# A change to a kernel

A Trainium2 kernel in raw Bass. Each change is traced through the code before it is run; then its result is given, and at the end why.

## The inputs

From the reference program:

~~~python
kernel_name = 'mk_adaln_d1_jaxref_r2_370ba4'
~~~

The reference program's inputs, by name, type and shape:

~~~text
L0_attn_x: float32 [8, 2048, 512]
L0_attn_time_decay: float32 [512]
L0_attn_time_first: float32 [512]
L0_attn_Wk: float32 [512, 512]
L0_attn_Wv: float32 [512, 512]
L0_attn_Wr: float32 [512, 512]
L0_attn_Wo: float32 [512, 512]
L0_attn_ln_gamma: float32 [512]
L0_attn_ln_beta: float32 [512]
L0_ffn_router_w0: float32 [512, 32]
L0_ffn_wg0: float32 [32, 512, 256]
L0_ffn_wu0: float32 [32, 512, 256]
L0_ffn_wd0: float32 [32, 256, 512]
L0_ffn_router_w1: float32 [512, 32]
L0_ffn_wg1: float32 [32, 512, 256]
L0_ffn_wu1: float32 [32, 512, 256]
L0_ffn_wd1: float32 [32, 256, 512]
L0_c: float32 [8, 512]
L0_wmod: float32 [512, 3072]
~~~

## The kernel

This version passes the check below. Parts that the changes do not touch are left out, as marked.

~~~python
from contextlib import ExitStack
import concourse.bass as bass
import concourse.mybir as mybir
P = 128
F32 = mybir.dt.float32
F32R = mybir.dt.float32r
BF16 = mybir.dt.bfloat16
U32 = mybir.dt.uint32
ALU = mybir.AluOpType
ACT = mybir.ActivationFunctionType
AX_X = mybir.AxisListType.X
EPS = 1e-5
TT = 512
TJ = TT // P
BANK = 512
NBANK = 8
CA1, SA, CB1, SB, GA, GBH = range(6)
PROJ = ((0, 1, 2), (8, 9, 10), (11, 12, 13), (18, 20, 21))
OUTP, RANK, BACKT, LOGIT, FRONTT = 3, 7, 14, 19, 22
GROUPS = 26
def wait(eng, sem, value):
    if isinstance(value, int) and value <= 0:
        return
    eng.wait_ge(sem, value)
def gate(eng, *waits):
    waits = [(sem, value if isinstance(value, int) else eng.to_reg(value)) for sem, value in waits]
    if not isinstance(waits[0][1], int):
        eng.wait_ge(waits[0][0], 1)
    for sem, value in waits:
        wait(eng, sem, value)
def cnt(b, s, per, k):
    if isinstance(b, int):
        return (4 * b + s) * per + k
    return b * (4 * per) + (s * per + k)
def dcnt(b, s, k=1):
    q = 16 * k
# ... lines 37 to 64 stand in the diff
    KC = C // P
    STEPS = N // TT
    SPB = T // TT
    G, E = 2, rw.shape[1] // 2
    GE = G * E
    H = 256
    WROW = KC * 2 * H + (H // P) * C
    ROWS = GE * N // P
    TILES = 2 * N // P + E
# ... lines 74 to 80 stand in the diff
    list_d = nc.dram_tensor("list_d", ((ROWS + 1) * P, 2), F32, kind="Internal").ap()
    wsp_d = nc.dram_tensor("wsp_d", (GE * P, 2 * WROW), F32, kind="Internal").ap()
    with ExitStack() as whole:
        ident = whole.enter_context(nc.sbuf_tensor("ident", [P, P], F32))
        ps = whole.enter_context(nc.psum_tensor("ps", [P, NBANK, BANK], F32))
# ... lines 86 to 90 left out
def stage_a(nc, L):
    B, KC, GE, E, G, C = L["B"], L["KC"], L["GE"], L["E"], L["G"], L["C"]
    N, wex, out = L["N"], L["wex"], L["out"]
    ps, ident, base, first_entry = L["ps"], L["ident"], L["base"], L["first_entry"]
    xf, mod_d, h2g_d, list_d, wsp_d = L["xf"], L["mod_d"], L["h2g_d"], L["list_d"], L["wsp_d"]
    ROWS = L["ROWS"]
    R = TJ * G
    with ExitStack() as ctx:
        def sb(name, shape, dt=F32):
            return ctx.enter_context(nc.sbuf_tensor(name, shape, dt))
        def sem(name):
            return nc.alloc_semaphore(name)
        xin = sb("xin", [P, 4, TJ, C])
        hb = sb("hb", [P, TJ, C])
# ... lines 105 to 107 left out
        wTh = sb("wTh", [P, 3, KC, C], F32R)
        wTl = sb("wTl", [P, 3, KC, C], F32R)
        woh = sb("woh", [P, KC, C], F32R)
        wol = sb("wol", [P, KC, C], F32R)
# ... lines 112 to 117 left out
        kv = sb("kv", [P, TT])
        wk = sb("wk", [P, TT])
        aa = sb("aa", [P, 2, TT])
# ... lines 121 to 128 stand in the diff
        lgt = sb("lgt", [P, R, E])
        m8 = sb("m8", [P, R, 8])
        i8 = sb("i8", [P, R, 8], U32)
# ... lines 132 to 140 left out
        mod = sb("mod", [P, 5, C])
# ... lines 142 to 150 left out
        half = sb("half", [P, TJ])
        stf, mvf, vaf, rsf = sb("stf", [P, TJ, 6]), sb("mvf", [P, TJ, 2]), sb("vaf", [P, TJ]), sb("rsf", [P, TJ])
        nmg = sb("nmg", [P, TJ])
        stg, mvg, vag, rsg = sb("stg", [P, TJ, 6]), sb("mvg", [P, TJ, 2]), sb("vag", [P, TJ]), sb("rsg", [P, TJ])
        stb, mvb, vab, rsb = sb("stb", [P, TJ, 6]), sb("mvb", [P, TJ, 2]), sb("vab", [P, TJ]), sb("rsb", [P, TJ])
        setup(nc, L, locals())
        x_in = [sem(f"x_in{i}") for i in range(4)]
# ... lines 158 to 164 stand in the diff
        logit_done = sem("logit_done")
        frontT_done = sem("frontT_done")
        out_done = sem("out_done")
# ... lines 168 to 174 left out
        stg_hi = sem("stg_hi")
# ... lines 176 to 180 left out
        h_half, h_ready = sem("h_half"), sem("h_ready")
# ... lines 182 to 194 left out
        wo_scaled, stg_lo = sem("wo_scaled"), sem("stg_lo")
        def bank(s, q):
            return ps[:, (s * GROUPS + q) % NBANK, :]
# ... lines 198 to 202 left out
        def bank_free(pe, b, s, q):
            at = s * GROUPS + q - NBANK
            while isinstance(b, int) and at > -GROUPS and not worked(4 * b + at // GROUPS, at % GROUPS):
                at -= NBANK
            s0, q0 = at // GROUPS, at % GROUPS
# ... lines 208 to 223 left out
        def _(sp):
            def load_x(b, s):
                row = (b * (4 * TT) + s * TT) if s < 4 else ((b + 1) % B) * (4 * TT) + (s - 4) * TT
                gate(sp, (x1_out, cnt(b, s - 4, 16, 16)), (h2_half, cnt(b, s - 4, 4, 4)))
                sp.dma_start(xin[:, s % 4], xf[bass.ds(row, TT), :].rearrange("(j p) c -> p j c", p=P)
                             ).then_inc(x_in[s % 4], 16)
            def store_x1(b, s):
                wait(sp, x1_ready, cnt(b, s, 4, 4))
                row = b * (4 * TT) + s * TT
                sp.dma_start(out[bass.ds(row, TT), :].rearrange("(j p) c -> p j c", p=P), xin[:, s % 4]
                             ).then_inc(x1_out, 16)
            def store_h2(b, s):
                wait(sp, h2_ready, cnt(b, s, 4, 4))
                row = b * (4 * TT) + s * TT
                sp.dma_start(h2g_d[bass.ds(row, TT), 0:C].rearrange("(j p) c -> p j c", p=P), h2[:]
                             ).then_inc(h2_out, 16)
            def spread_gate(b):
                sp.dma_start(h2g_d[bass.ds(b * (4 * TT), 4 * TT), C:2 * C],
                             mod_d[bass.ds(b, 1), GBH * C:(GBH + 1) * C].to_broadcast([4 * TT, C])
                             ).then_inc(gb_out, 16)
            def load_mod(b, first, n, sem_):
                sp.dma_start(mod[:, first:first + n, :].rearrange("p r c -> p (r c)"),
# ... lines 246 to 299 stand in the diff
            load_mod(0, CA1, 2, modf_in)
            load_x(0, 1)
            load_mod(0, CB1, 2, modb_in)
            load_mod(0, GA, 1, ga_in)
            stage_in(0, 0)
            stage_in(0, 1)
            rows = list_d[0:ROWS * P, :].rearrange("(p a n) c -> p a (n c)", p=P, n=8 * P)
            pattern = h2T[:].rearrange("p k t -> p (k t)")
            sp.dma_start(rows, pattern.unsqueeze(1).to_broadcast([P, ROWS // (8 * P), 8 * P * 2])).then_inc(listed, 16)
# ... lines 309 to 311 left out
            for at in (N, N + P):
                for half in range(2):
                    sp.dma_start(h2g_d[at:at + P, half * C:(half + 1) * C], zero).then_inc(zeroed, 16)
                sp.dma_start(out[at:at + P, :], zero).then_inc(zeroed, 16)
# ... lines 316 to 320 left out
            store_x1(B, -1)
            store_h2(B, -1)
            stage_out(B - 1, JOBS - 1)
# ... lines 324 to 337 stand in the diff
                nc.tensor.matmul(o, lh, rh, start=first, stop=False)
                nc.tensor.matmul(o, lh, rl, start=False, stop=False)
                return nc.tensor.matmul(o, ll, rh, start=False, stop=last)
# ... lines 341 to 373 left out
                        last = nc.tensor.transpose(bank(s, FRONTT + k)[:, j * P:(j + 1) * P],
                                                   hb[:, j, k * P:(k + 1) * P], ident[:])
                    last.then_inc(frontT_done, 1)
# ... lines 377 to 383 stand in the diff
                    for k in range(KC):
                        last = split3(bank(s, OUTP + j), sTh[:, k, t], sTl[:, k, t],
                                      woh[:, k, :], wol[:, k, :], k == 0, k == KC - 1)
# ... lines 387 to 426 left out
        def _(act):
# ... lines 428 to 436 left out
                                     bias=bias[:, 2, dc:dc + 1]).then_inc(r_sig, 1)
            def hi(b, s, dc):
                act.wait_ge(s_ready, cnt(b, s, 4, dc + 1))
# ... lines 440 to 455 stand in the diff
                wait(act, w_ready, cnt(b, s - 1, 2, 2))
                nc.scalar.activation(e2[:], d2[:], ACT.Exp).then_inc(exped, 1)
                for r in range(R):
                    nc.scalar.activation(lgt[:, r, :], lgt[:, r, :], ACT.Exp, bias=nm[:, r:r + 1],
                                         accum_out=den[:, r:r + 1]).then_inc(exped, 1)
            def turned(b, s):
                for k in range(KC):
# ... lines 463 to 466 left out
                    nc.scalar.copy(h2T[:, k, :], bank(s, BACKT + k)).then_inc(h2T_copied, 1)
            def logits(b, s):
# ... lines 469 to 471 left out
                nc.scalar.copy(lgt[:].rearrange("p r e -> p (r e)"), bank(s, LOGIT)[:, 0:R * E]).then_inc(lg_copied, 1)
# ... lines 473 to 477 left out
            def front(b, s):
                for k in range(KC):
                    act.wait_ge(frontT_done, cnt(b, s + 1, 4, k + 1))
                    wait(act, proj_done, cnt(b, s, 12, 12))
# ... lines 482 to 513 stand in the diff
                step(0, s, True)
            with act.Fori(1, B) as b:
                for s in range(4):
                    step(b, s, False)
# ... lines 518 to 522 left out
        def _(pool):
            def rstd(var_sem, var, per_done, rs, done, b, s):
                pool.wait_ge(var_sem, cnt(b, s, 1, 1))
                wait(pool, per_done, cnt(b, s - 1, 4, 4))
                nc.gpsimd.tensor_tensor(rs[:], var[:], half[:], ALU.pow).then_inc(done, 1)
            def receive(b, s, dc):
                pool.wait_ge(wkv_ready, cnt(b, s, 4, dc + 1))
                pool.wait_ge(r_sig, cnt(b, s, 4, dc + 1))
# ... lines 531 to 550 stand in the diff
                nc.gpsimd.tensor_tensor(sTl[:, dc, :], sg[:, dc % 2, :], sTh[:, dc, :].bitcast(F32),
                                        ALU.subtract).then_inc(s_split, 1)
            def scatter(b, s, first, last):
                if first == 0:
                    if isinstance(b, int) and b == 0 and s == 0:
                        pool.wait_ge(listed, 32)
                    gate(pool, (slot_ready, cnt(b, s, 1, 1)), (w_ready, cnt(b, s, 2, 2)), (id_ready, cnt(b, s, 1, 1)))
                for i in range(first, last):
                    nc.gpsimd.indirect_dma_start(
                        out=list_d, out_offset=bass.IndirectOffsetOnAxis(ap=sidx[:, s % 2, i:i + 1], axis=0),
# ... lines 561 to 598 stand in the diff
                step(0, s, True)
            with pool.Fori(1, B) as b:
                for s in range(4):
                    step(b, s, False)
            rstd(b_var, vab, h2_ready, rsb, b_rstd, B, -1)
            scatter(B, -2, 0, 16)
            scatter(B, -1, 0, 16)
# ... lines 606 to 608 left out
        def _(dve):
            V = nc.vector
            def norm_front(b, s, part):
                u = s % 4
                if part == 0:
# ... lines 614 to 617 left out
                    for j in range(TJ):
                        gate(dve, (f_stats, cnt(b, s, 4, j + 1)),
# ... lines 620 to 624 left out
                elif part == 1:
                    if s % 4 == 0:
                        row = b + s // 4
                        dve.wait_ge(modf_in, 16 * (row + 1) if isinstance(b, int) else b * 16 + (s // 4 + 1) * 16)
                    wait(dve, frontT_done, cnt(b, s - 1, 4, 4))
                    for j in range(TJ):
                        V.scalar_tensor_tensor(out=hb[:, j, :], in0=xin[:, u, j, :], scalar=mvf[:, j, 0:1],
                                               in1=mod[:, CA1, :], op0=ALU.subtract, op1=ALU.mult).then_inc(h_half, 1)
                elif part == 2:
                    dve.wait_ge(f_rstd, cnt(b, s, 1, 1))
                    for j in range(TJ):
                        dve.wait_ge(h_half, cnt(b, s, 4, j + 1))
                        V.scalar_tensor_tensor(out=hb[:, j, :], in0=hb[:, j, :], scalar=rsf[:, j:j + 1],
                                               in1=mod[:, SA, :], op0=ALU.mult, op1=ALU.add).then_inc(h_ready, 1)
                    for j in range(TJ):
                        dve.wait_ge(h_ready, cnt(b, s, 4, j + 1))
                        wait(dve, g_aggr, cnt(b, s - 1, 4, 4))
                        V.bn_stats(stg[:, j, :], hb[:, j, :]).then_inc(g_stats, 1)
                    for j in range(TJ):
                        gate(dve, (g_stats, cnt(b, s, 4, j + 1)),
                             (g_var, cnt(b, s - 1, 1, 1)), (g_nm, cnt(b, s - 1, 1, 1)))
                        V.bn_aggr(mvg[:, j, :], stg[:, j, :]).then_inc(g_aggr, 1)
# ... lines 647 to 649 left out
                else:
                    dve.wait_ge(g_rstd, cnt(b, s, 1, 1))
                    wait(dve, z_ready, cnt(b, s - 1, 4, 4))
                    V.scalar_tensor_tensor(out=nmg[:], in0=mvg[:, :, 0], scalar=-1.0, in1=rsg[:],
                                           op0=ALU.mult, op1=ALU.mult).then_inc(g_nm, 1)
            def split_x(b, s):
                for k in range(KC):
                    dve.wait_ge(x_hi, cnt(b, s + 1, 4, k + 1))
                    V.tensor_tensor(xTl[:, k, :], bank(s, FRONTT + k), xTh[:, k, :].bitcast(F32),
                                    ALU.subtract).then_inc(x_split, 1)
            def chunk(b, s, dc):
# ... lines 661 to 664 left out
                V.scalar_tensor_tensor(out=kv[:], in0=bank(s, PROJ[dc][1]), scalar=bias[:, 1, dc:dc + 1],
                                       in1=kb[:], op0=ALU.add, op1=ALU.mult).then_inc(kv_ready, 1)
# ... lines 667 to 674 left out
                V.scalar_tensor_tensor(out=wk[:], in0=kv[:], scalar=gs[:, dc, s:s + 1],
                                       in1=pw[:, dc, :], op0=ALU.mult, op1=ALU.mult).then_inc(wk_ready, 1)
                dve.wait_ge(wk_ready, cnt(b, s, 4, dc + 1))
                dve.wait_ge(carry, cnt(b, s, 4, dc + 1))
                V.tensor_tensor_scan(cs[:, 1:TT + 1], ones[:, 0:1].to_broadcast([P, TT]), wk[:],
                                     cs[:, 0:1], ALU.mult, ALU.add).then_inc(scan, 1)
# ... lines 681 to 683 left out
                V.scalar_tensor_tensor(out=aa[:, u, :], in0=kv[:], scalar=tfc[:, dc:dc + 1],
                                       in1=cs[:, 0:TT], op0=ALU.mult, op1=ALU.add).then_inc(wkv_ready, 1)
            def residual(b, s):
# ... lines 687 to 694 left out
                for j in range(TJ):
                    gate(dve, (b_stats, cnt(b, s, 4, j + 1)),
# ... lines 697 to 701 left out
            def modulate(b, s):
# ... lines 703 to 706 left out
                for j in range(TJ):
                    V.scalar_tensor_tensor(out=h2[:, j, :], in0=xin[:, s % 4, j, :], scalar=mvb[:, j, 0:1],
                                           in1=mod[:, CB1, :], op0=ALU.subtract, op1=ALU.mult).then_inc(h2_half, 1)
                dve.wait_ge(b_rstd, cnt(b, s, 1, 1))
                for j in range(TJ):
                    dve.wait_ge(h2_half, cnt(b, s, 4, j + 1))
                    V.scalar_tensor_tensor(out=h2[:, j, :], in0=h2[:, j, :], scalar=rsb[:, j:j + 1],
                                           in1=mod[:, SB, :], op0=ALU.mult, op1=ALU.add).then_inc(h2_ready, 1)
            def topk(b, s):
                for r in range(R):
                    if r == 0:
                        gate(dve, (lg_copied, cnt(b, s, 1, 1)),
                             (top_idx, cnt(b, s - 1, 8, 8)), (top_kept, cnt(b, s - 1, 2, 2)))
                    V.max(m8[:, r, :], lgt[:, r, :]).then_inc(top_max, 1)
                for r in range(R):
                    gate(dve, (top_max, cnt(b, s, 8, r + 1)), (idx_f, cnt(b, s - 1, 1, 1)))
                    V.max_index(i8[:, r, :], m8[:, r, :], lgt[:, r, :]).then_inc(top_idx, 1)
                wait(dve, exped, cnt(b, s - 1, 9, 9))
                V.tensor_scalar(nm[:], m8[:, :, 0], -1.0, None, ALU.mult).then_inc(top_kept, 1)
                V.tensor_tensor(d2[:], m8[:, :, 1], m8[:, :, 0], ALU.subtract).then_inc(top_kept, 1)
# ... lines 727 to 733 left out
                V.tensor_tensor(hit[:], iota[:].unsqueeze(1).unsqueeze(1).to_broadcast([P, 2, R, E]),
                                ixf[:].rearrange("p r k -> p k r").unsqueeze(3).to_broadcast([P, 2, R, E]),
# ... lines 736 to 740 left out
            def place(b, s):
# ... lines 742 to 746 left out
                V.tensor_tensor(qq[:], o[:, 0:TJ * GE].rearrange("p (j e) -> p j e", j=TJ),
                                base[:].unsqueeze(1).to_broadcast([P, TJ, GE]), ALU.add).then_inc(rank_read, 1)
# ... lines 749 to 751 left out
                V.tensor_tensor(hit[:].rearrange("p k r e -> p k (r e)"), hit[:].rearrange("p k r e -> p k (r e)"),
                                qq[:].rearrange("p j e -> p (j e)").unsqueeze(1).to_broadcast([P, 2, R * E]),
                                ALU.mult).then_inc(at_hit, 1)
# ... lines 755 to 762 left out
                V.tensor_tensor(wv[:, :, 1], e2[:], wv[:, :, 0], ALU.mult).then_inc(w_ready, 1)
# ... lines 764 to 784 left out
            for part in range(4):
                norm_front(0, 0, part)
# ... lines 787 to 799 left out
def setup(nc, L, A):
    B, KC, C, E, GE = L["B"], L["KC"], L["C"], L["E"], L["GE"]
# ... lines 802 to 805 left out
     oneb, bias, tdc, tfc, gmc, btc, half, hit, h2T, pairs, mod, aa, sg) = (A[n] for n in names)
# ... lines 807 to 814 left out
    with ExitStack() as ctx:
        def sem(name):
            return nc.alloc_semaphore(name)
# ... lines 818 to 827 left out
        def _(sp):
            for i, t in enumerate((tdc, tfc, gmc, btc)):
                sp.dma_start(t[:], L["vec"][i]).then_inc(small_in, 16)
            sp.dma_start(aa[:, 0, 0:KC * B], L["cT"]).then_inc(small_in, 16)
            for w in range(3):
                sp.dma_start(raw[w], L["wkvr"][w].rearrange("(k p) d -> p k d", p=P)).then_inc(raw_in[w], 16)
# ... lines 834 to 838 left out
            sp.dma_start(rws[:], L["rw"].rearrange("(k p) e -> p k e", p=P)).then_inc(rw_in, 16)
            for i, r in enumerate(ORDER):
                sp.wait_ge(row_done, i + 1)
                sp.dma_start(L["mod_d"][:, r * C:(r + 1) * C], mrow[i]).then_inc(mod_out, 16)
# ... lines 843 to 870 left out
        def _(act):
# ... lines 872 to 875 left out
            for w in range(3):
                act.wait_ge(scaled, KC * (w + 1))
                nc.scalar.copy(wTh[:, w], raw[w]).then_inc(hi, 1)
        @block.tensor
        def _(pe):
            for w in range(3):
# ... lines 882 to 884 left out
                for dc in range(KC):
                    for k in range(KC):
                        at = w * KC + dc
                        last = nc.tensor.matmul(ps[:, 6, at:at + 1], raw[w][:, k, dc * P:(dc + 1) * P],
# ... lines 889 to 898 left out
        def _(dve):
# ... lines 900 to 906 left out
            V.tensor_tensor(csil, cin, csig, ALU.mult).then_inc(silu, 1)
            for w in range(3):
                dve.wait_ge(raw_in[w], 16)
                dve.wait_ge(biased, w + 1)
                for k in range(KC):
                    V.tensor_scalar(raw[w][:, k, :], raw[w][:, k, :], gmc[:, k:k + 1], None,
                                    ALU.mult).then_inc(scaled, 1)
            V.tensor_copy(bias[:].rearrange("p w k -> p (w k)"), ps[:, 6, 0:3 * KC])
            for w in range(3):
                dve.wait_ge(hi, w + 1)
                V.tensor_tensor(wTl[:, w], raw[w], wTh[:, w].bitcast(F32), ALU.subtract)
# ... lines 918 to 921 left out
            while m < TT:
                V.tensor_tensor(pw[:, :, m:2 * m], pw[:, :, 0:m], tdn.unsqueeze(2).to_broadcast([P, KC, m]),
                                ALU.mult).then_inc(chain, 1)
                n[0] += 1
                dve.wait_ge(chain, n[0])
                link(V.tensor_tensor(tdn, tdn, tdn, ALU.mult))
                m *= 2
            for i in range(3):
                link(V.tensor_tensor(gs[:, :, i + 1:i + 2], gs[:, :, i:i + 1], tdn.unsqueeze(2), ALU.mult))
            for i, r in enumerate(ORDER):
# ... lines 932 to 937 left out
                else:
                    sign, size = kv[0:B, :], wk[0:B, :]
                    link(V.tensor_scalar(size, p, -1.0, None, ALU.mult))
                    link(V.tensor_tensor(size, size, p, ALU.max))
                    link(V.tensor_scalar(size, size, 0.25, 0.5 if r == GBH else 1.0, ALU.max, ALU.mult))
                    link(V.tensor_scalar(sign, p, 0.0, 2.0, ALU.is_ge, ALU.mult))
                    V.scalar_tensor_tensor(out=mrow[i], in0=sign, scalar=-1.0, in1=size, op0=ALU.add,
                                           op1=ALU.mult).then_inc(row_done, 1)
                    dve.wait_ge(row_done, i + 1)
def stage_c(nc, L):
    KC, C, H, N, E, GE, G, B = L["KC"], L["C"], L["H"], L["N"], L["E"], L["GE"], L["G"], L["B"]
    ROWS, TILES, SLOTS, COLS = L["ROWS"], L["TILES"], L["SLOTS"], L["COLS"]
    ps, ident, base, first_entry = L["ps"], L["ident"], L["base"], L["first_entry"]
    h2g_d, list_d, wsp_d, wex, out = L["h2g_d"], L["list_d"], L["wsp_d"], L["wex"][1], L["out"]
# ... lines 952 to 954 left out
    RING = 8
    NIT = SLOTS // 8
    PER = TILES // W
    with ExitStack() as ctx:
        def sb(name, shape, dt=F32):
            return ctx.enter_context(nc.sbuf_tensor(f"c_{name}", shape, dt))
        def sem(name):
            return ctx.enter_context(nc.semaphore(f"c_{name}"))
# ... lines 963 to 979 left out
        over = sb("over", [P, COLS])
        row = sb("row", [P, COLS])
# ... lines 982 to 988 left out
        before = sb("before", [1, COLS * P])
        odd = sb("odd", [P, COLS * P])
        must = sb("must", [1, COLS * P], U32)
        wt = sb("wt", [P, W, 2 * KC * 2 * H + 2 * HC * C], F32R)
        xg = sb("xg", [P, RING, 2 * C])
# ... lines 994 to 999 left out
        yo = sb("yo", [P, 4, C])
        wc = sb("wc", [P, 4])
        stg = sb("stg", [P, 3, 1024])
        sgh = sb("sgh", [P, 3, 1024], F32R)
        numbered, chain, listed, l_in = sem("numbered"), sem("chain"), sem("listed"), sem("l_in")
        t_done, t_idx, t_ws, t_exp = sem("t_done"), sem("t_idx"), sem("t_ws"), sem("t_exp")
        w_gu, w_d = ([sem(f"{n}{u}") for u in range(W)] for n in ("w_gu", "w_d"))
        x_in = [sem(f"x_in{r}") for r in range(RING)]
        xT_done, gu_done, hT_done, y_done = sem("xT_done"), sem("gu_done"), sem("hT_done"), sem("y_done")
        x_hi, x_lo, silu, h_ready, h_hi, h_lo = (sem(n) for n in ("x_hi", "x_lo", "silu", "h_ready", "h_hi", "h_lo"))
        wc_ready, y_ready, added = sem("wc_ready"), sem("y_ready"), [sem("added0"), sem("added1")]
        t_max, t_must = sem("t_max"), sem("t_must")
        stg_hi, stg_lo = sem("stg_hi"), sem("stg_lo")
        stg_in, stg_out = ([sem(f"{n}{k}") for k in range(3)] for n in ("stg_in", "stg_out"))
# ... lines 1014 to 1017 left out
        def job(it, k, per=1):
# ... lines 1019 to 1021 left out
        def _(sp):
            def expert(n):
                return sp.value_load(eord[0:1, bass.ds(n, 1)], min_val=0, max_val=GE - 1)
            def weights(it, s):
# ... lines 1026 to 1028 left out
                loads = ((w_gu[u], gu_done, 0, GU), (w_d[u], y_done, GU, GU + 2 * HC * C))
                if isinstance(n, int) and n < W:
                    for sem_, _, a, z in loads:
                        sp.dma_start(wt[:, u, a:z].bitcast(F32), wsp_d[bass.ds(e * P, P), a:z]).then_inc(sem_, 16)
                    return
                for sem_, used, a, z in loads:
                    gate(sp, (used, cp(it, s - W)))
                    old = expert(n - W)
                    with sp.If_ne(sp.to_reg(e), sp.to_reg(old)):
                        sp.dma_start(wt[:, u, a:z].bitcast(F32), wsp_d[bass.ds(e * P, P), a:z]).then_inc(sem_, 16)
                    with sp.Else():
                        sp.sem_inc(sem_, 16)
            def turn(it):
                for s in range(8):
                    weights(it, s)
            sp.wait_ge(t_exp, 1)
            turn(0)
            with sp.Fori(1, E) as it:
                turn(it)
            for k in range(3):
                sp.wait_ge(stg_out[k], E * 32)
            with sp.Fori(E, NIT) as it:
                turn(it)
            for u in range(W):
                sp.wait_ge(w_gu[u], 16 * (SLOTS // W))
                sp.wait_ge(w_d[u], 16 * (SLOTS // W))
        @block.gpsimd
        def _(pool):
            def gather(n):
                nc.gpsimd.indirect_dma_start(
                    out=xg[:, n % RING, :], out_offset=None, in_=h2g_d,
                    in_offset=bass.IndirectOffsetOnAxis(ap=idx[:, n:n + 1], axis=0)).then_inc(x_in[n % RING], 16)
# ... lines 1061 to 1070 left out
                    in_offset=bass.IndirectOffsetOnAxis(ap=rowu[:, c:c + 1], axis=0)).then_inc(l_in, 16)
            pool.wait_ge(t_idx, 1)
            for n in range(RING):
# ... lines 1074 to 1079 stand in the diff
                    pool.wait_ge(added[(n - 1) % 2], need)
                elif n > 0:
                    pool.wait_ge(added[(n - 1) % 2], 16)
                if n > 1:
                    pool.wait_ge(added[n % 2], 16 * (n // 2))
# ... lines 1085 to 1092 stand in the diff
        def _(pe):
            def split3(o, lh, ll, rh, rl, first, last):
                nc.tensor.matmul(o, lh, rh, start=first, stop=False)
                nc.tensor.matmul(o, lh, rl, start=False, stop=False)
                return nc.tensor.matmul(o, ll, rh, start=False, stop=last)
            def turn_x(it, s):
                r = s % RING
                pe.wait_ge(x_in[r], rnd(it, s, RING))
# ... lines 1101 to 1105 left out
            def gate_up(it, s):
# ... lines 1107 to 1109 left out
                wait(pe, h_ready, cp(it, s - 2))
# ... lines 1111 to 1114 left out
            def turn_h(it, s):
                v = s % 2
                pe.wait_ge(h_ready, cp(it, s))
# ... lines 1118 to 1121 left out
            def down(it, s):
# ... lines 1123 to 1125 left out
                wait(pe, y_ready, cp(it, s - 2))
                for q in range(HC):
                    hi, lo = (wt[:, u, a + q * C:a + (q + 1) * C] for a in (GU, GU + HC * C))
                    last = split3(ps[:, 6 + v, :], hTh[:, v, q, :], hTl[:, v, q, :], hi, lo, q == 0, q == HC - 1)
                last.then_inc(y_done, 1)
            def turn(it, first=False, final=False):
                for s in range(8):
                    gate_up(it, s)
                    if not (first and s == 0):
                        down(it, s - 1) if s else down(it - 1, 7)
                    if not (final and s >= 6):
                        turn_x(it, s + 2)
                    turn_h(it, s)
# ... lines 1139 to 1157 left out
            turn(0, first=True)
            with pe.Fori(1, NIT - 1) as it:
                turn(it)
            turn(NIT - 1, final=True)
            down(NIT - 1, 7)
        @block.scalar
        def _(act):
            def swish(it, s):
                act.wait_ge(gu_done, cp(it, s))
                wait(act, h_ready, cp(it, s - 2))
                nc.scalar.activation(sil[:, s % 2, :], ps[:, s % 2, 0:H], ACT.Silu).then_inc(silu, 1)
            def xhi(it, s):
                act.wait_ge(xT_done, cp(it, s))
                wait(act, gu_done, cp(it, s - 2))
                nc.scalar.copy(xh[:, s % 2].rearrange("p k t -> p (k t)"), ps[:, 4 + s % 2, :]).then_inc(x_hi, 1)
            def hhi(it, s):
                act.wait_ge(hT_done, cp(it, s))
                wait(act, y_done, cp(it, s - 2))
                nc.scalar.copy(hTh[:, s % 2].rearrange("p q t -> p (q t)"), ps[:, 2 + s % 2, 0:H]).then_inc(h_hi, 1)
            def weight(it, s):
                wait(act, y_ready, cp(it, s - 4))
                nc.scalar.copy(wc[:, s % 4:s % 4 + 1], ws[:, bass.ds(it * 8 + s, 1)]).then_inc(wc_ready, 1)
            def split_in(it, k):
                rows = bass.ds(it * P, P)
                wait(act, stg_out[k], it * 32)
                act.dma_start(stg[:, k], wex[rows, k * 1024:(k + 1) * 1024]).then_inc(stg_in[k], 16)
            def split_hi(it, k):
                act.wait_ge(stg_in[k], it * 16 + 16)
                nc.scalar.copy(sgh[:, k], stg[:, k]).then_inc(stg_hi, 1)
            def split_out(it, k):
                rows = bass.ds(it * P + E * P, P)
                act.wait_ge(stg_lo, job(it, k))
                for col, tile in zip(PARTS[k], (sgh[:, k].bitcast(F32), stg[:, k])):
                    act.dma_start(wsp_d[rows, col:col + 1024], tile).then_inc(stg_out[k], 16)
            def turn(it, splitting=False, first=False, final=False):
                for s in range(8):
                    swish(it, s)
                    if not (final and s >= 6):
                        xhi(it, s + 2)
                    hhi(it, s)
                    weight(it, s)
                    if splitting:
                        if s in (0, 3, 6):
                            split_hi(it, s // 3)
                        if s in (1, 4, 7):
                            split_out(it, s // 3)
                        if s == 2 and not first:
                            split_in(it, 2)
                        if s in (4, 7) and not (isinstance(it, int) and it == E - 1):
                            split_in(it + 1, s // 3 - 1)
# ... lines 1208 to 1212 left out
            turn(0, splitting=True, first=True)
            with act.Fori(1, E - 1) as it:
                turn(it, splitting=True)
            turn(E - 1, splitting=True)
            with act.Fori(E, NIT - 1) as it:
                turn(it)
            turn(NIT - 1, final=True)
        @block.vector
        def _(dve):
# ... lines 1222 to 1227 left out
            def find_lists():
                V.memset(ones[:], 1.0)
                link(V.tensor_tensor(tiles[:], base[:], first_entry[:], ALU.subtract))
# ... lines 1231 to 1237 left out
                for g in range(G):
                    last = V.tensor_tensor_scan(cum[:, g * E:(g + 1) * E], ones[:, 0:1].to_broadcast([P, E]),
                                                tiles[:, g * E:(g + 1) * E], start[:, g:g + 1], ALU.mult, ALU.add)
                dve.wait_ge(numbered, 1)
                link(V.tensor_scalar(sgrp[:], slot[:], 1.0 * TILES, None, ALU.is_ge))
                link(V.tensor_scalar(sg288[:], sgrp[:], 1.0 * TILES, None, ALU.mult))
                V.tensor_scalar(lim[:], sgrp[:], 1.0 * E, E - 1.0, ALU.mult, ALU.add)
                link(V.tensor_tensor(loc[:], slot[:], sg288[:], ALU.subtract))
# ... lines 1246 to 1249 left out
                link(V.scalar_tensor_tensor(out=place[:], in0=lane[:], scalar=1.0 * PER, in1=deep[:],
                                            op0=ALU.mult, op1=ALU.add))
                cumb = cum[:].unsqueeze(1).to_broadcast([P, COLS, GE])
                link(V.tensor_tensor(past[:], cumb, place[:].unsqueeze(2).to_broadcast([P, COLS, GE]), ALU.is_le))
                V.tensor_reduce(eidx[:], past[:], AX_X, ALU.add)
                link(V.tensor_tensor(ended[:], past[:], cumb, ALU.mult))
# ... lines 1256 to 1258 left out
                link(V.tensor_tensor(began[:], place[:], began[:], ALU.subtract))
                link(V.scalar_tensor_tensor(out=row[:], in0=eidx[:], scalar=1.0 * (N // P), in1=began[:],
                                            op0=ALU.mult, op1=ALU.add))
                link(V.scalar_tensor_tensor(out=row[:], in0=over[:], scalar=2.0 * ROWS, in1=row[:],
                                            op0=ALU.mult, op1=ALU.add))
                link(V.tensor_scalar(row[:], row[:], 1.0 * ROWS, None, ALU.min))
                V.tensor_tensor(eidx[:], eidx[:], lim[:], ALU.min)
                V.tensor_copy(rowu[:], row[:]).then_inc(listed, 1)
            def keep_lists():
# ... lines 1268 to 1270 left out
                link(V.scalar_tensor_tensor(out=cand[:], in0=lists[:, :, :, 0], scalar=1.0 * N, in1=lists[:, :, :, 0],
                                            op0=ALU.is_lt, op1=ALU.mult))
# ... lines 1273 to 1275 left out
                link(V.scalar_tensor_tensor(out=odd[:], in0=flat(0), scalar=1.0 * N, in1=odd[:],
                                            op0=ALU.is_ge, op1=ALU.mult))
# ... lines 1278 to 1292 left out
                link(V.tensor_tensor(meet[:, 0, 0:n1], meet[:, 0, 0:n1], meet[:, 1, 0:n1], ALU.mult))
                dve.wait_ge(numbered, 2)
                V.scalar_tensor_tensor(out=must[:, 0:n1], in0=meet[:, 0, 0:n1], scalar=16.0, in1=before[:, 0:n1],
                                       op0=ALU.mult, op1=ALU.add).then_inc(t_must, 1)
            def hidden(it, s):
# ... lines 1298 to 1300 left out
                V.tensor_tensor(hh[:, v, :], ps[:, v, H:2 * H], sil[:, v, :], ALU.mult).then_inc(h_ready, 1)
            def xlo(it, s):
                dve.wait_ge(x_hi, cp(it, s))
                V.tensor_tensor(xl[:, s % 2].rearrange("p k t -> p (k t)"), ps[:, 4 + s % 2, :],
                                xh[:, s % 2].rearrange("p k t -> p (k t)").bitcast(F32), ALU.subtract).then_inc(x_lo, 1)
            def hlo(it, s):
                dve.wait_ge(h_hi, cp(it, s))
                V.tensor_tensor(hTl[:, s % 2].rearrange("p q t -> p (q t)"), ps[:, 2 + s % 2, 0:H],
                                hTh[:, s % 2].rearrange("p q t -> p (q t)").bitcast(F32), ALU.subtract).then_inc(h_lo, 1)
            def weigh(it, s):
# ... lines 1311 to 1313 left out
                V.scalar_tensor_tensor(out=yo[:, s % 4, :], in0=ps[:, 6 + s % 2, :], scalar=wc[:, s % 4:s % 4 + 1],
                                       in1=xg[:, s % RING, C:2 * C], op0=ALU.mult, op1=ALU.mult).then_inc(y_ready, 1)
            def stage_lo(it, k):
                dve.wait_ge(stg_hi, job(it, k))
                V.tensor_tensor(stg[:, k].bitcast(F32R), stg[:, k], sgh[:, k].bitcast(F32), ALU.subtract).then_inc(stg_lo, 1)
            def turn(it, first=False, splitting=False, final=False):
                for s in range(8):
                    hidden(it, s)
                    if not (first and s == 0):
                        weigh(it, s - 1) if s else weigh(it - 1, 7)
                    if not (final and s >= 6):
                        xlo(it, s + 2)
                    hlo(it, s)
                    if splitting and s in (0, 3, 6):
                        stage_lo(it, s // 3)
# ... lines 1329 to 1332 left out
            turn(0, first=True, splitting=True)
            with dve.Fori(1, E) as it:
                turn(it, splitting=True)
            with dve.Fori(E, NIT - 1) as it:
                turn(it)
            turn(NIT - 1, final=True)
            weigh(NIT - 1, 7)
def kernel(**inputs):
# ... lines 1341 to 1345 left out
    E, C, H = a["L0_ffn_wg0"].shape
    KC, HC = C // P, H // P
    def experts(i):
        wg, wu = (a[f"L0_ffn_{n}{i}"].reshape(E, KC, P, H) for n in ("wg", "wu"))
        gu = np.stack([wg, wu], axis=3).transpose(0, 2, 1, 3, 4).reshape(E * P, KC * 2 * H)
        wd = a[f"L0_ffn_wd{i}"].reshape(E, HC, P, C).transpose(0, 2, 1, 3).reshape(E * P, HC * C)
        return np.concatenate([gu, wd], axis=1)
    arrays = {
# ... lines 1354 to 1357 left out
        "wo": a["L0_attn_Wo"].T,
# ... lines 1359 to 1368 left out
    out = nc.dram_tensor("out", (x.shape[0] * x.shape[1] + 2 * P, C), mybir.dt.from_np(x.dtype), kind="ExternalOutput").ap()
    build(nc, t["x"], t["vec"], t["wkvr"], t["wo"], t["rw"],
# ... lines 1371 to 1373 left out
~~~

## The check

Each version is built for the chip and then run in the instruction-level simulator with its race detector on. The run must end, and the outputs must be finite and agree with the reference within bounds. A version can fail by a data race, a semaphore race, a deadlock, NaN or inf, wrong values, a read of memory that it has not written, or a refusal by the build. The simulator fills memory that was never written with NaN and refuses most reads of bytes that still belong to an earlier tile.

## Change 1, to the kernel above

~~~diff
--- before.py
+++ after.py
@@ -37,28 +37,27 @@
     if isinstance(b, int):
         return (2 * b + s // 2 + 1) * q
     return b * (2 * q) + (s // 2 + 1) * q
-def jobs_of(s):
-    first = (0, 4, 7, 10, 14)
-    return range(first[s], first[s + 1])
-JOBS = 14
-SPLITS = 12
-HALF_OF = {1: 0, 2: 1}
+JOBS = 28
+PER_STEP = 7
+WO_PART = {2: 0, 3: 1, 4: 2, 5: 3}
+SPLITS = JOBS - len(WO_PART)
 def split_no(j):
-    return j if j == 0 else j - len(HALF_OF)
+    return j if j < 2 else j - len(WO_PART)
 def jn(b, j, per, k):
     if isinstance(b, int):
         return (b * JOBS + j) * per + k
     return b * (JOBS * per) + (j * per + k)
 def jin(b, j):
     if isinstance(b, int):
-        return (b * (JOBS // 2) + j // 2 + 1) * 16
-    return b * (JOBS // 2 * 16) + (j // 2 + 1) * 16
+        return (b * (JOBS // 4) + j // 4 + 1) * 16
+    return b * (JOBS // 4 * 16) + (j // 4 + 1) * 16
 def jout(b, j):
-    done = j if j <= 0 else max(j - 2, 1)
+    row, at = (0, j) if j >= 0 else (-1, j + JOBS)
+    n = row * (SPLITS // 2) + sum(i not in WO_PART for i in range(at % 2, at + 1, 2))
     if isinstance(b, int):
-        return (b * SPLITS + done) * 32
-    return b * (SPLITS * 32) + done * 32
-PARTS = ((0, 2048), (1024, 3072), (4096, 5120))
+        return (b * (SPLITS // 2) + n) * 32
+    return b * (SPLITS // 2 * 32) + n * 32
+PARTS = ((0, 2048), (512, 2560), (1024, 3072), (1536, 3584), (4096, 5120), (4608, 5632))
 def build(nc, x, vec, wkvr, wo, rw, wex, cT, wmod, out):
     B, T, C = x.shape
     N = B * T
@@ -74,7 +73,7 @@
     SLOTS = G * TILES
     COLS = -(-SLOTS // P)
     assert SPB == 4 and KC == 4 and C == BANK and TILES % 8 == 0 and N % P == 0 and E == B * 4
-    assert GROUPS * SPB % NBANK == 0 and SPLITS == 3 * 4 and WROW == 3 * 1024
+    assert GROUPS * SPB % NBANK == 0 and SPLITS == 6 * 4 and WROW == 6 * 512
     xf = x.rearrange("b t c -> (b t) c")
     mod_d = nc.dram_tensor("mod_d", (B, 6 * C), F32, kind="Internal").ap()
     h2g_d = nc.dram_tensor("h2g_d", (N + 2 * P, 2 * C), F32, kind="Internal").ap()
@@ -121,8 +120,8 @@
         sTh = sb("sTh", [P, KC, TT], F32R)
         sTl = sb("sTl", [P, KC, TT], F32R)
         h2 = sb("h2", [P, TJ, C])
-        sraw = sb("sraw", [P, 2, 1024])
-        shigh = sb("shigh", [P, 1024], F32R)
+        sraw = sb("sraw", [P, 4, C])
+        shigh = sb("shigh", [P, 2, C], F32R)
         sidx = sb("sidx", [P, 2, R * 2], U32)
         pairs = sb("pairs", [P, 2, R * 2, 2])
         rws = sb("rws", [P, KC, GE])
@@ -158,7 +157,8 @@
         x1_out, h2_out, gb_out = sem("x1_out"), sem("h2_out"), sem("gb_out")
         modf_in, modb_in, ga_in = sem("modf_in"), sem("modb_in"), sem("ga_in")
         listed, zeroed = sem("listed"), sem("zeroed")
-        stg_in, stg_out = [sem("stg_in0"), sem("stg_in1")], sem("stg_out")
+        stg_in = [sem(f"stg_in{i}") for i in range(4)]
+        stg_out = [sem("stg_out0"), sem("stg_out1")]
         scattered = [sem("scattered0"), sem("scattered1")]
         proj_done = sem("proj_done")
         backT_done = sem("backT_done")
@@ -246,54 +246,50 @@
                              mod_d[bass.ds(b, 1), first * C:(first + n) * C].to_broadcast([P, n * C])
                              ).then_inc(sem_, 16)
             def split_at(b, j):
-                e, part = split_no(j) // 3, split_no(j) % 3
+                e, part = split_no(j) // 6, split_no(j) % 6
                 return bass.ds(b * (4 * P) + e * P, P), part
             def stage_out(b, j):
                 wait(sp, stg_lo, jn(b, j, 1, 1))
-                if j not in HALF_OF:
+                if j not in WO_PART:
                     rows, part = split_at(b, j)
-                    for col, tile in zip(PARTS[part], (shigh[:].bitcast(F32), sraw[:, j % 2])):
-                        sp.dma_start(wsp_d[rows, col:col + 1024], tile).then_inc(stg_out, 16)
+                    for col, tile in zip(PARTS[part], (shigh[:, j % 2].bitcast(F32), sraw[:, j % 4])):
+                        sp.dma_start(wsp_d[rows, col:col + C], tile).then_inc(stg_out[j % 2], 16)
             def stage_in(b, j):
                 at = b
                 if j >= JOBS:
                     b, j, at = b + 1, j - JOBS, (b + 1) % B
-                gate(sp, (stg_lo, jn(b, j - 2, 1, 1)), (stg_out, jout(b, j - 1)))
-                u = j % 2
-                if j in HALF_OF:
-                    half = HALF_OF[j]
-                    src = L["wo"][half * 2 * P:(half + 1) * 2 * P, :].rearrange("(k p) d -> p k d", p=P)
-                    sp.dma_start(sraw[:, u].rearrange("p (k d) -> p k d", k=2), src).then_inc(stg_in[u], 16)
+                gate(sp, (stg_lo, jn(b, j - 4, 1, 1)), (stg_out[j % 2], jout(b, j - 4)))
+                if j in WO_PART:
+                    k = WO_PART[j]
+                    sp.dma_start(sraw[:, j % 4], L["wo"][k * P:(k + 1) * P, :]).then_inc(stg_in[j % 4], 16)
                 else:
                     rows, part = split_at(at, j)
-                    sp.dma_start(sraw[:, u], wex[0][rows, part * 1024:(part + 1) * 1024]).then_inc(stg_in[u], 16)
+                    sp.dma_start(sraw[:, j % 4], wex[0][rows, part * C:(part + 1) * C]).then_inc(stg_in[j % 4], 16)
             def step(b, s, first):
-                jobs = list(jobs_of(s))
-                def stored(j):
+                def turn(i):
+                    j = s * PER_STEP + i
                     if not (first and j == 0):
                         stage_out(b - 1 if j == 0 else b, (j - 1) % JOBS)
-                def loaded(j):
-                    if not (first and j == 0):
-                        stage_in(b, j + 1)
-                stored(jobs[0])
+                    stage_in(b, j + 2)
+                turn(0)
                 load_x(b, s + 2)
-                loaded(jobs[0])
+                turn(1)
+                turn(2)
                 if s == 2:
-                    gate(sp, (wo_scaled, 2 * b + 2), (h_ready, cnt(b, 3, 4, 4)))
+                    gate(sp, (wo_scaled, 4 * b + 4), (h_ready, cnt(b, 3, 4, 4)))
                     load_mod((b + 1) % B, CA1, 2, modf_in)
                     load_mod((b + 1) % B, GA, 1, ga_in)
-                stored(jobs[1])
                 if not (first and s == 0):
                     store_x1(b, s - 1)
-                loaded(jobs[1])
+                turn(3)
                 if not (first and s == 0):
                     store_h2(b, s - 1)
                 if s == 0 and not first:
                     wait(sp, h2_ready, cnt(b, -1, 4, 4))
                     load_mod(b, CB1, 2, modb_in)
-                for j in jobs[2:]:
-                    stored(j)
-                    loaded(j)
+                turn(4)
+                turn(5)
+                turn(6)
                 if s == 3:
                     spread_gate(b)
             load_x(0, 0)
@@ -324,14 +320,15 @@
             sp.wait_ge(x1_out, 16 * 4 * B)
             sp.wait_ge(h2_out, 16 * 4 * B)
             sp.wait_ge(gb_out, 16 * B)
-            sp.wait_ge(stg_out, 32 * SPLITS * B)
+            for par in range(2):
+                sp.wait_ge(stg_out[par], 32 * SPLITS // 2 * B)
             for par in range(2):
                 sp.wait_ge(x_in[par], 16 * (B + 1))
                 sp.wait_ge(x_in[2 + par], 16 * B)
             sp.wait_ge(modf_in, 16 * (B + 1))
             sp.wait_ge(ga_in, 16 * (B + 1))
-            sp.wait_ge(stg_in[0], 16 * (JOBS // 2 * B + 1))
-            sp.wait_ge(stg_in[1], 16 * (JOBS // 2 * B))
+            for i in range(4):
+                sp.wait_ge(stg_in[i], 16 * (JOBS // 4 * B + (i < 2)))
         @block.tensor
         def _(pe):
             def split3(o, lh, ll, rh, rl, first, last):
@@ -377,7 +374,7 @@
             def output(b, s):
                 pe.wait_ge(s_split, cnt(b, s - 1, 4, 4))
                 if s == 1:
-                    pe.wait_ge(stg_lo, jn(b, 2, 1, 1))
+                    pe.wait_ge(stg_lo, jn(b, 5, 1, 1))
                 for j in range(TJ):
                     t = slice(j * P, (j + 1) * P)
                     bank_free(pe, b, s, OUTP + j)
@@ -440,16 +437,15 @@
                 wait(act, out_done, cnt(b, s - 1, 4, 4))
                 nc.scalar.copy(sTh[:, dc, :], sg[:, dc % 2, :]).then_inc(s_hi, 1)
             def stage_hi(b, j):
-                act.wait_ge(stg_in[j % 2], jin(b, j))
-                if j in HALF_OF:
-                    half = HALF_OF[j]
-                    act.wait_ge(wo_scaled, 2 * b + (half + 1))
+                act.wait_ge(stg_in[j % 4], jin(b, j))
+                if j in WO_PART:
+                    act.wait_ge(wo_scaled, 4 * b + (WO_PART[j] + 1))
                     wait(act, out_done, cnt(b, -1, 4, 4))
-                    dst = woh[:, 2 * half:2 * half + 2, :].rearrange("p k d -> p (k d)")
+                    dst = woh[:, WO_PART[j], :]
                 else:
-                    wait(act, stg_out, jout(b, j))
-                    dst = shigh[:]
-                nc.scalar.copy(dst, sraw[:, j % 2]).then_inc(stg_hi, 1)
+                    wait(act, stg_out[j % 2], jout(b, j - 2))
+                    dst = shigh[:, j % 2]
+                nc.scalar.copy(dst, sraw[:, j % 4]).then_inc(stg_hi, 1)
             def soften(b, s):
                 act.wait_ge(top_kept, cnt(b, s, 2, 2))
                 act.wait_ge(top_idx, cnt(b, s, 8, 8))
@@ -482,32 +478,34 @@
                     nc.scalar.copy(xTh[:, k, :], bank(s, FRONTT + k)).then_inc(x_hi, 1)
             def step(b, s, first):
                 back_too = not (first and s == 0)
-                jobs = list(jobs_of(s))
+                at = s * PER_STEP
                 chunk_k(b, s, 0)
                 chunk_r(b, s, 0)
                 if not (first and s < 2):
                     soften(b, s - 2)
+                stage_hi(b, at)
                 hi(b, s, 0)
+                stage_hi(b, at + 1)
                 normed(b, s)
                 chunk_k(b, s, 1)
-                stage_hi(b, jobs[0])
+                stage_hi(b, at + 2)
                 chunk_r(b, s, 1)
                 chunk_k(b, s, 2)
                 if back_too:
                     turned(b, s)
                 hi(b, s, 1)
-                stage_hi(b, jobs[1])
+                stage_hi(b, at + 3)
                 chunk_r(b, s, 2)
                 chunk_k(b, s, 3)
+                stage_hi(b, at + 4)
                 if back_too:
                     logits(b, s)
                 hi(b, s, 2)
-                stage_hi(b, jobs[2])
                 front(b, s)
+                stage_hi(b, at + 5)
                 chunk_r(b, s, 3)
                 hi(b, s, 3)
-                for j in jobs[3:]:
-                    stage_hi(b, j)
+                stage_hi(b, at + 6)
             normed(0, -1)
             front(0, -1)
             for s in range(4):
@@ -531,20 +529,19 @@
                 nc.gpsimd.tensor_tensor(sg[:, dc % 2, :], sg[:, dc % 2, :], aa[:, dc % 2, :], ALU.mult
                                         ).then_inc(s_ready, 1)
             def scale_wo(b, j):
-                if HALF_OF[j] == 0:
+                if WO_PART[j] == 0:
                     pool.wait_ge(ga_in, (b + 1) * 16 if isinstance(b, int) else b * 16 + 16)
-                pool.wait_ge(stg_in[j % 2], jin(b, j))
-                half = sraw[:, j % 2].rearrange("p (k d) -> p k d", k=2)
-                nc.gpsimd.tensor_tensor(half, half, mod[:, GA:GA + 1, :].to_broadcast([P, 2, C]),
-                                        ALU.mult).then_inc(wo_scaled, 1)
+                pool.wait_ge(stg_in[j % 4], jin(b, j))
+                nc.gpsimd.tensor_tensor(sraw[:, j % 4], sraw[:, j % 4], mod[:, GA, :], ALU.mult).then_inc(wo_scaled, 1)
             def stage_lo(b, j):
                 pool.wait_ge(stg_hi, jn(b, j, 1, 1))
-                if j in HALF_OF:
-                    half = HALF_OF[j]
-                    dst, high = (t[:, 2 * half:2 * half + 2, :].rearrange("p k d -> p (k d)") for t in (wol, woh))
+                if j in WO_PART:
+                    dst, high = wol[:, WO_PART[j], :], woh[:, WO_PART[j], :]
                 else:
-                    dst, high = sraw[:, j % 2].bitcast(F32R), shigh[:]
-                nc.gpsimd.tensor_tensor(dst, sraw[:, j % 2], high.bitcast(F32), ALU.subtract).then_inc(stg_lo, 1)
+                    dst, high = sraw[:, j % 4].bitcast(F32R), shigh[:, j % 2]
+                nc.gpsimd.tensor_tensor(dst, sraw[:, j % 4], high.bitcast(F32), ALU.subtract).then_inc(stg_lo, 1)
+                if j + 1 in WO_PART:
+                    scale_wo(b, j + 1)
             def lo(b, s, dc):
                 pool.wait_ge(s_hi, cnt(b, s, 4, dc + 1))
                 wait(pool, out_done, cnt(b, s - 1, 4, 4))
@@ -561,38 +558,36 @@
                         in_=pairs[:, s % 2, i, :], in_offset=None).then_inc(scattered[s % 2], 16)
             def step(b, s, first):
                 old = not (first and s < 2)
-                jobs = list(jobs_of(s))
+                at = s * PER_STEP
                 rstd(f_var, vaf, h_ready, rsf, f_rstd, b, s + 1)
                 receive(b, s, 0)
+                stage_lo(b, at)
                 lo(b, s, 0)
                 rstd(g_var, vag, z_ready, rsg, g_rstd, b, s + 1)
+                stage_lo(b, at + 1)
                 if not (first and s == 0):
                     rstd(b_var, vab, h2_ready, rsb, b_rstd, b, s - 1)
-                stage_lo(b, jobs[0])
                 if old:
-                    scatter(b, s - 2, 0, 5)
+                    scatter(b, s - 2, 0, 4)
+                stage_lo(b, at + 2)
                 receive(b, s, 1)
-                if s == 0:
-                    scale_wo(b, 1)
                 if old:
-                    scatter(b, s - 2, 5, 7)
+                    scatter(b, s - 2, 4, 6)
                 lo(b, s, 1)
+                stage_lo(b, at + 3)
                 if old:
-                    scatter(b, s - 2, 7, 10)
-                stage_lo(b, jobs[1])
+                    scatter(b, s - 2, 6, 9)
                 receive(b, s, 2)
                 if old:
-                    scatter(b, s - 2, 10, 12)
+                    scatter(b, s - 2, 9, 11)
+                stage_lo(b, at + 4)
                 lo(b, s, 2)
-                if s == 0:
-                    scale_wo(b, 2)
                 if old:
-                    scatter(b, s - 2, 12, 16)
-                stage_lo(b, jobs[2])
+                    scatter(b, s - 2, 11, 16)
+                stage_lo(b, at + 5)
                 receive(b, s, 3)
                 lo(b, s, 3)
-                for j in jobs[3:]:
-                    stage_lo(b, j)
+                stage_lo(b, at + 6)
             rstd(f_var, vaf, h_ready, rsf, f_rstd, 0, 0)
             rstd(g_var, vag, z_ready, rsg, g_rstd, 0, 0)
             for s in range(4):
@@ -1074,6 +1069,9 @@
                 gather(n)
             pool.wait_ge(t_must, 1)
             for n in range(SLOTS):
+                pool.wait_ge(y_ready, n + 1)
+                if n + RING < SLOTS:
+                    gather(n + RING)
                 need = pool.value_load(must[0:1, n - 1:n], min_val=16, max_val=8 * SLOTS) if n > 2 else 0
                 pool.wait_ge(y_ready, n + 1)
                 if n > 2:
@@ -1085,8 +1083,6 @@
                 nc.gpsimd.indirect_dma_start(
                     out=out, out_offset=bass.IndirectOffsetOnAxis(ap=idx[:, n:n + 1], axis=0),
                     in_=yo[:, n % 4, :], in_offset=None, compute_op=ALU.add).then_inc(added[n % 2], 16)
-                if n + RING < SLOTS:
-                    gather(n + RING)
             for par in range(2):
                 pool.wait_ge(added[par], 8 * SLOTS)
         @block.tensor
~~~

### Trace

1. The diff in order.
 - Constants: `JOBS` 14→28, `PER_STEP` 7, `WO_PART` {2:0,3:1,4:2,5:3}, `SPLITS` 24. `jin` counts per 4 slots and `jout` per parity. The module-level `PARTS` goes from three column pairs to six, spaced 512.
 - The assert becomes `WROW == 6 * 512`.
 - Buffers: `sraw` [P,2,1024]→[P,4,C], `shigh` [P,1024]→[P,2,C]. Semaphores: four `stg_in`, two `stg_out`.
 - SP: `stage_out`, `stage_in` and `step` are rewritten, and so are the tail waits.
 - PE: `output` waits for `stg_lo` of job 5.
 - ACT: `stage_hi` and its seven placements.
 - Pool in stage a: `scale_wo`, `stage_lo`, the step order and the scatter ranges.
 - Pool in stage_c: `gather(n + RING)` moves ahead of the scatter, behind a new `y_ready` wait.

2. Space and shapes. With C = 512, `sraw` stays 2048 floats and `shigh` 1024, so nothing grows. `wsp_d` columns for a group-0 expert: parts 0..3 go to high 0, 512, 1024, 1536 and low 2048, 2560, 3072, 3584. Parts 4 and 5 go to 4096, 4608 and 5120, 5632. Together they tile 0..6144 once.

3. Job numbering. `split_no`: jobs 0,1→0,1 and 6..27→2..23, which is 24 pieces, 4 experts of 6 per batch. WO jobs take no number.

4. Is a `sraw` slot reloaded too early? `stage_in(b, j)` gates on `stg_lo` `jn(b, j - 4, 1, 1)` and `stg_out[j%2]` `jout(b, j - 4)`.
 - For b=0, j=6: job 2 is WO; `jout(0,2)` counts job 0 only, 32. Job 2's last reader is `stage_lo(2)`, covered by `stg_lo` ≥ 3.
 - For j=10: evens 0 and 6 give 64, so job 6's stores have landed.
 - For j=0 at b=0: n = -12 + 11 = -1, negative, so skipped.
 The slot is safe.

5. Is `shigh[:, j % 2]` overwritten under a store? `stage_hi` waits `stg_out[j % 2]` for `jout(b, j - 2)`. Job 8 waits for 64, jobs 0 and 6. Job 8's stores cannot be issued until `stg_lo` 9, hence after that wait, so only one job per `stg_out` semaphore is in flight. The increments do not mix.

6. `stg_in` counts. Each slot gets 7 loads per batch, and slots 0 and 1 one extra from jobs 28 and 29 of the last batch. The tail waits `16 * (JOBS // 4 * B + (i < 2))` match.

7. Could WO scaling deadlock? `scale_wo(b, j+1)` follows `stage_lo(j)` for j = 1..4 and waits for `stg_in` of that job. Job 2 is loaded in `turn(0)` and job 5 in `turn(3)`, after `store_x1(b, s - 1)`. `stage_hi` waits `wo_scaled` 4b+part+1, reached in order. `woh` and `wol` are rewritten only after `out_done` `cnt(b, -1, 4, 4)`, and the next reader waits `jn(b, 5, 1, 1)`, 6 at b=0, the last WO job. The order of PE and DVE steps is left out, so no cycle can be drawn from the printed lines; the group numbers put OUTP (3..6) ahead of the chunk 1 projections (8..10), which fits the earlier `stage_hi(b, at + 2)`.

8. Pool scatter ranges 0–4, 4–6, 6–9, 9–11, 11–16 cover 16 once. `mod[:, GA, :]` and one `sraw` slot are both [P, 512], legal elementwise operands in SBUF.

9. The moved gather. `gather(n + 8)` overwrites `xg[:, n % 8]`. Its last reader is `weigh(n)`, which reads `xg[:, s % RING, C:2 * C]` and increments `y_ready`; the PE transposes of that tile precede the matmuls behind `y_done`. The new `pool.wait_ge(y_ready, n + 1)` covers both. The scatter reads `yo`, not `xg`. This closes.

10. Who else uses a renamed or resized constant? `PARTS` is read in stage_c by ACT's `split_out`: `for col, tile in zip(PARTS[k], (sgh[:, k].bitcast(F32), stg[:, k]))`, then `act.dma_start(wsp_d[rows, col:col + 1024], tile)`. The diff leaves these lines alone. There, `stg` and `sgh` are still `[P, 3, 1024]`, and `split_in` still reads `wex[rows, k * 1024:(k + 1) * 1024]`. No printed line of stage_c gives a local `PARTS`, and the old global value is exactly the one these 1024-wide pieces need.

11. The new values with width 1024:
 - k=0: [0,1024) and [2048,3072).
 - k=1: [512,1536) and [2560,3584), where [1024,2048) and [3072,4096) were meant.
 - k=2: [1024,2048) and [3072,4096), where [4096,5120) and [5120,6144) were meant.
 So k=0 and k=1 overlap on [512,1024) and [2560,3072); k=1 and k=2 overlap on [1024,1536) and [3072,3584), on the same rows of `wsp_d`. Columns 4096..6144 of group 1 receive nothing.

12. Are the overlapping stores ordered? In `turn(0)`, `split_out(0, 0)` issues at s=1 and `split_out(0, 1)` at s=4. The second waits only `stg_lo` of `job(it, 1)`, which follows `stg_hi` and `stg_in[1]`. `stg_out[0]` is waited for in `split_in(it + 1, 0)`, which at s=4 stands after `split_out(it, 1)`. Nothing between waits for the first pair's completion. The Trainium skill's DMA page says two DMAs from the same engine or queue are not ordered in their writes; only the completion semaphore orders them. Two writes to the same DRAM bytes are thus unordered, in every iteration.

13. Later consequence. For group-1 experts, `weights` loads `wsp_d[..., GU:GU + 2 * HC * C]`, i.e. 4096..6144, which no store has written, so unwritten values would feed `down`. Those loads come after ACT has split the second group, later than the overlap in `turn(0)`.

14. Weighing. Stage a's new pipeline closes where its lines are printed, as does the moved gather. The fault is stage_c's use of the halved `PARTS`. The overlapping unordered DRAM stores come first, in the first turn of stage c; unwritten down-projection weights (NaN) would follow if a run got that far. The forecast is a data race on `wsp_d`, with NaN as the next likeliest report.

Verdict before the run: it fails with a data race (chance of passing: 4 in 100).

### Result

The version failed with a data race.

~~~text
RaceCondition: Single-core race (core 0)
WRITE(wsp_d) without proper synchronization with prior op WRITE(wsp_d) that updates c_stg_out0 to 16, but this WRITE only waited on c_stg_out0 >= 0 since its last clear or decrement (128 increments before that are not counted). Both are SDMA packets (numbered per (queue, engine) ring, over the whole run, in the order their producers registered them): prior is packets on HWDGE queue of Activation (qActDynamicHW) engines 0,1,2,3,4,5,6,7,8,9,10,11,12,13,14,15 (#3 on engine 0); current is packets on HWDGE queue of Activation (qActDynamicHW) engines 0,1,2,3,4,5,6,7,8,9,10,11,12,13,14,15 (#5 on engi [cut]
Prior Instruction I-21444 : ACT DMACopy wait:S[c_stg_lo]>=1 out=[dt.float32@wsp_d_set+25165824:[[6144, 128], [1, 1024]]] in=[dt.float32@c_sgh_set:[[3072, 128], [1, 1024]]] queue=qActDynamicHW mode=Copy oob_is_err=True cce_op=AluOpType.bypass single_packet=False ant_dge_precooked=True  update:S[c_stg_out0]+=16
Current Instruction I-21480 : ACT DMACopy wait:S[c_stg_lo]>=2 out=[dt.float32@wsp_d_set+25166336:[[6144, 128], [1, 1024]]] in=[dt.float32@c_sgh_set+1024:[[3072, 128], [1, 1024]]] queue=qActDynamicHW mode=Copy oob_is_err=True cce_op=AluOpType.bypass single_packet=False ant_dge_precooked=True  update:S[c_stg_out1]+=16
~~~

## Trying a fix

Steps 10 to 12 found it. I-21444 is piece 0's low store, at row 4096, column 0; I-21480 is piece 1's, 512 floats later, not 1024. Waiting `c_stg_lo` ≥ 2 leaves `c_stg_out0` at 0. `split_out` needs its own 1024-wide column table. The packet text is cut.

~~~diff
--- before.py
+++ after.py
@@ -59,4 +59,5 @@
     return b * (SPLITS // 2 * 32) + n * 32
 PARTS = ((0, 2048), (512, 2560), (1024, 3072), (1536, 3584), (4096, 5120), (4608, 5632))
+WIDE_PARTS = ((0, 2048), (1024, 3072), (4096, 5120))
 def build(nc, x, vec, wkvr, wo, rw, wex, cT, wmod, out):
     B, T, C = x.shape
@@ -1184,5 +1185,5 @@
                 rows = bass.ds(it * P + E * P, P)
                 act.wait_ge(stg_lo, job(it, k))
-                for col, tile in zip(PARTS[k], (sgh[:, k].bitcast(F32), stg[:, k])):
+                for col, tile in zip(WIDE_PARTS[k], (sgh[:, k].bitcast(F32), stg[:, k])):
                     act.dma_start(wsp_d[rows, col:col + 1024], tile).then_inc(stg_out[k], 16)
             def turn(it, splitting=False, first=False, final=False):
~~~

With starts 0, 1024 and 4096 for the high parts and 2048, 3072 and 5120 for the low ones, the six 1024-wide stores tile columns 0 to 6143 once, so they neither overlap nor leave the down weights unwritten. Stage a keeps its 512-wide pieces. No buffer, count or wait changes. The remaining risk is a fault that the race hid, in the moved gather or in stage a's values; both traced clean on the printed lines. Chance of passing: 88 in 100.

The patched version passed the check.

The run confirms that `WIDE_PARTS` closes the overlap, and the patch cures the fault; it was not run on a chip. It gives up nothing: stage a keeps its 512-wide pieces and the gather stays moved. Writing the table inside `split_out` would mend it too. One slip in the cause: "piece 0's low store". I-21444 reads `c_sgh_set` and writes column 0, so it is the high store.

## Why change 1 failed

The rule that decides the case is that two DMAs on one queue are not ordered in their writes; a completion semaphore orders them. It comes from the race message and the Trainium skill's DMA page. Before the change the old `PARTS` protected these stores, because its 1024-wide pieces were disjoint.

A chip would be harmed: even ordered, the stores put group-1 weights in wrong columns and leave 4096 to 6143 unwritten (not run).

The trace in hindsight. The forecast was right, by the true cause. Steps 10 to 12 decided it and hold: the second user of `PARTS`, the overlap and the missing completion wait.

Steps 7, 9 and 13 lean partly on left-out lines: the PE and DVE step order, the waits of `weigh`, and the order of slots to experts. The patched version keeps stage a's new pipeline and the moved gather, so the doubts of steps 7 and 9 are settled, for the simulator only.

Step 13's second fault, the unwritten down-projection columns, was not reached by any run. The patched version does not have it, since its third pair covers them.

To carry over. When a change resizes a module-level table for one stage, find every other reader of that name and recompute its ranges with that reader's own width. Being on one queue does not order overlapping DMA stores; a completion wait between them does.
